# A change to a kernel

A Trainium2 kernel in raw Bass. Each change is traced through the code before it is run; then its result is given, and at the end why.

## The inputs

The reference program's inputs, by name, type and shape:

~~~text
L0_attn_x: float32 [4, 512, 256]
L0_attn_wq_codes: float32 [256, 2048]
L0_attn_wq_scales: float32 [8, 2048]
L0_attn_bq: float32 [2048]
L0_attn_wk_codes: float32 [256, 2048]
L0_attn_wk_scales: float32 [8, 2048]
L0_attn_bk: float32 [2048]
L0_attn_wv_codes: float32 [256, 2048]
L0_attn_wv_scales: float32 [8, 2048]
L0_attn_bv: float32 [2048]
L0_attn_wo_codes: float32 [2048, 256]
L0_attn_wo_scales: float32 [64, 256]
L0_attn_bo: float32 [256]
L0_ffn_W: float32 [256, 256]
L0_ffn_gate_w: float32 [8, 256]
L0_ffn_A: float32 [8, 16, 256]
L0_ffn_B: float32 [8, 256, 16]
L0_c: float32 [4, 256]
L0_wmod: float32 [256, 1536]
~~~

## The kernel

This version passes the check below. Parts that the changes do not touch are left out, as marked.

~~~python
import concourse.bass as bass
from concourse import mybir
from contextlib import ExitStack
def kernel_body(
    nc: bass.Bass,
    x: bass.AP,
    wq_codes: bass.AP,
    wq_scales: bass.AP,
    bq: bass.AP,
    wk_codes: bass.AP,
    wk_scales: bass.AP,
    bk: bass.AP,
# ... lines 13 to 25 left out
):
# ... lines 27 to 31 left out
    B, S, D = x.shape
    FEAT = wq_codes.shape[1]
    HD = 128
    P = 128
    PAIRS = FEAT // (2 * HD)
    PW = 2 * HD
    DC = D // P
    QT = S // P
    BLK = D // wq_scales.shape[0]
# ... lines 41 to 43 left out
    EXP, RANK = lora_a.shape[0], lora_a.shape[1]
# ... lines 45 to 50 left out
    NT = B * QT
    SCORE_SCALE = float(HD) ** -0.5
    assert D == 256 and S == 512 and ER == P and B == 4
    with ExitStack() as ctx:
# ... lines 55 to 63 left out
        x_nat, x_parts = sb_shared("x_nat", [P, NT, D], [P, 8, S])
        hT_hi = sb("hT_hi", [P, DC, B * S], f32r)
        hT_lo = sb("hT_lo", [P, DC, B * S], f32r)
        z, z_parts = sb_shared("z", [P, 2, QT, D], [P, 4, S])
        y_acc = sb("y_acc", [P, NT, D])
        wmod_1 = y_acc[:, 0:(GA - SA) * P * DC // D].rearrange("p t d -> p (t d)").rearrange("p (c n) -> p c n", c=DC)
# ... lines 70 to 95 left out
        ga_bo = sb("ga_bo", [P, 2, D])
        bv_wo = ga_bo[:, 0]
        bo_row = ga_bo[:, 0]
        ga_row = stage[:, 1:3].rearrange("p i n -> p (i n)").rearrange("p (b d) -> p b d", d=D)
# ... lines 100 to 109 left out
        gb_row, gb_parts = sb_shared("gb_row", [P, B, D], [P, 2, S])
        stats = sb("stats", [P, B, QT, 6])
        mv = sb("mv", [P, B, QT, 2])
# ... lines 113 to 122 left out
        wmod_2 = y_acc[:, 2 * QT:NT].rearrange("p t d -> p (t d)").rearrange("p (c n) -> p c n", c=DC)
        w_raw = stage[:, 4].rearrange("p (c d) -> p c d", c=O // P)
        a_raw = stage[:, 5, 0:D]
        g_raw = stage[0:EXP, 5, D:2 * D]
# ... lines 127 to 133 left out
        gate_rows_out = (ga_bo[0:B, 1], agT[:, :, :].rearrange("p c n -> p (c n)")[0:B, 0:D])
# ... lines 135 to 140 left out
        z_2 = h2T_a[:, 0].rearrange("p c (t d) -> p (c t) d", d=D)
# ... lines 142 to 148 left out
        from_x, from_z = halves_of(x_nat[:, :, :]), z[:, :, :, :].rearrange("p j t d -> p (j t d)").rearrange("p (i s) -> p i s", s=S)
# ... lines 150 to 175 left out
        logit = scratch[:, 6 * GT * EXP + NT * EXP:6 * GT * EXP + 2 * NT * EXP].rearrange("p (t e) -> p t e", e=EXP)
        wmat = scratch[:, 5 * GT * EXP:5 * GT * EXP + NT * EXP].rearrange("p (t e) -> p t e", e=EXP)
# ... lines 178 to 186 left out
        f_banks = [*score_ps[0:2], *y_ps, score_ps[2], score_ps[0], o_ps[0], ky_ps]
# ... lines 188 to 207 left out
        dense_mm, neg_ok = sem("dense_mm"), sem("neg_ok")
# ... lines 209 to 211 left out
        ln_step, ln_var, ln_rstd, z_ok = (sem(n) for n in ("ln_step", "ln_var", "ln_rstd", "z_ok"))
# ... lines 213 to 227 left out
        ag_mm, router_step, margin_ok, e2_ok, f_mm = (sem(n) for n in ("ag_mm", "router_step", "margin_ok", "e2_ok", "f_mm"))
        ag_ev, wmat_ok, wg_ok = sem("ag_ev"), sem("wmat_ok"), [sem(f"wg_ok{b}") for b in range(B)]
        hw_ok, hw_tr, hwT_ok, res_ok, stored = (sem(n) for n in ("hw_ok", "hw_tr", "hwT_ok", "res_ok", "stored"))
# ... lines 231 to 235 left out
        gate_dram = nc.dram_tensor("gate_rows", (B, 2, D), f32, kind="Internal").ap()
        mod_cols = wmod.rearrange("(c p) n -> p c n", p=P)
        CODES = dict(q=wq_codes, k=wk_codes, v=wv_codes, o=wo_codes)
# ... lines 239 to 290 left out
        def load_weights(queue, m, p):
            if m == "o":
                rows = CODES[m].rearrange("(h p) d -> p h d", p=P)
                queue.dma_start(codes[m][:, :, :], rows[:, bass.ds(2 * p, 2), :]).then_inc(ld_w[m], 16)
                for j in range(2):
                    start = 2 * NB * D * p + j * NB * D
                    src = bass.AP(SCALES[m].tensor, start, [[D, NB], [0, BLK], [1, D]])
# ... lines 298 to 305 left out
        def load_first(queue, m):
            if m == "o":
                rows = CODES[m].rearrange("(h p) d -> p h d", p=P)[:, 0:2]
            else:
                rows = CODES[m].rearrange("(c p) f -> p c f", p=P)[:, :, 0:PW]
            queue.dma_start(codes[m][:, :, :], rows).then_inc(ld_w_first[m], 16)
            if m == "o":
                for a in range(NB):
                    src = bass.AP(SCALES[m].tensor, a * D, [[0, BLK], [NB * D, 2], [1, PW]])
                    queue.dma_start(scales[m][BLK * a:BLK * (a + 1)], src).then_inc(ld_w_first[m], 16)
        def load_rows(queue, m):
            src = bass.AP(SCALES[m].tensor, 0, [[FEAT, NB], [NB * FEAT, 2], [1, PW]])
            queue.wait_ge(rows_zero, 1 + "kqv".index(m))
            queue.dma_start(scale_rows[m][0:NB], src).then_inc(ld_rows[m], 16)
        def first_scales(m):
            return {"q": o_ps[0], "k": o_ps[1], "v": score_ps[1]}[m][:, :].rearrange("p (c n) -> p c n", c=2)
        mod_banks = (ky_ps, qv_ps)
        half_banks = dict(q=(qv_ps, o_ps[0]), k=(ky_ps, o_ps[1]))
        def half_tokens(u):
            return slice(u * S // 2, (u + 1) * S // 2)
        block = ctx.enter_context(nc.Block())
        @block.sync
        def _(sp):
            sp.dma_start(c_raw[:, :], cond.rearrange("b (c p) -> (b c) p", p=P)).then_inc(ld_c, 16)
            first = x[0].rearrange("(p t) d -> p t d", p=P)
            sp.dma_start(x_nat[:, 0:2], first[:, 0:2]).then_inc(ld_x_first, 16)
            sp.dma_start(x_nat[:, 2:QT], first[:, 2:QT]).then_inc(ld_x[0], 16)
            sp.dma_start(wmod_1, mod_cols[:, :, 0:GA * P]).then_inc(ld_wmod, 16)
            def load_x(b):
                sp.dma_start(x_nat[:, b * QT:(b + 1) * QT], x[b].rearrange("(p t) d -> p t d", p=P)).then_inc(ld_x[b], 16)
            load_first(sp, "k")
            load_first(sp, "q")
            second = x[1].rearrange("(p t) d -> p t d", p=P)
            sp.dma_start(x_nat[:, QT:QT + 2], second[:, 0:2]).then_inc(ld_x1_first, 16)
            sp.dma_start(x_nat[:, QT + 2:2 * QT], second[:, 2:QT]).then_inc(ld_x[1], 16)
            load_first(sp, "v")
            load_x(2)
            load_first(sp, "o")
            load_x(3)
            sp.dma_start(wmod_2, mod_cols[:, :, GA * P:MODS * P]).then_inc(ld_wmod2, 16)
            def pair(p, first=False, last=False):
                for s in range(SPP - 1 if last else SPP):
                    n = SPP * p + s
                    par = s % 2
                    sp.wait_ge(pB_ok, QT * (n + 1))
                    for a in range(G):
                        for g in range(G):
                            sp.dma_start(flat(pT32[32 * g:32 * (g + 1), par, a]),
                                         flat(pB[32 * a:32 * (a + 1), par, g])).then_inc(p_land[par][a // 2], 16)
            pair(0, first=True)
            with sp.Fori(1, PAIRS - 1) as p:
                pair(p)
            pair(PAIRS - 1, last=True)
            for i in range(2 * B):
                sp.wait_ge(res_ok, i + 1)
                rows = out[i // 2].rearrange("(p t) d -> p t d", p=P)
                sp.dma_start(rows[:, 2 * (i % 2):2 * (i % 2) + 2], x_nat[:, 2 * i:2 * i + 2]).then_inc(stored, 16)
            sp.wait_ge(stored, 16 * 2 * B)
        @block.gpsimd
        def _(pool):
            pool.memset(ident[:, :], 0.0).then_inc(ident_0, 1)
            pool.wait_ge(ident_0, 1)
            pool.affine_select(out=ident[:, :], in_=ident[:, :], compare_op=ALU.not_equal, fill=1.0,
                               base=0, pattern=[[-1, P]], channel_multiplier=1).then_inc(ident_ok, 1)
            pool.memset(bv_wo, 0.0).then_inc(bv_zero, 1)
            pool.memset(minus_half[:, :], -0.5).then_inc(half_ok, 1)
            pool.memset(ones[:, :, :], 1.0).then_inc(half_ok, 1)
            pool.memset(minus_one[:, :], -1.0).then_inc(half_ok, 1)
            for e in range(EXP):
                pool.memset(iota8[:, :, e:e + 1], float(e)).then_inc(iota_ok, 1)
            pool.wait_ge(half_ok, 3)
            def inverse_std(i):
                pool.wait_ge(ln_var, i + 1)
                if i > 0:
                    pool.tensor_tensor(mv[:, i % B, :, 0], mv[:, i % B, :, 0], minus_one[:, :].to_broadcast([P, QT]),
                                       ALU.mult).then_inc(neg_ok, 1)
                pool.tensor_tensor(rstd[:, i % B], var_eps[:, i % B], minus_half[:, :].to_broadcast([P, QT]),
                                   ALU.pow).then_inc(ln_rstd, 1)
                if i > 0:
                    pool.wait_ge(ln_rstd, i + 1)
                    pool.wait_ge(neg_ok, i)
                    pool.tensor_tensor(shift[:, i % B], rstd[:, i % B], mv[:, i % B, :, 0], ALU.mult).then_inc(shift_ok, 1)
            def product(m, p):
                if isinstance(p, int) and p == 0:
                    pool.wait_ge(ld_w_first[m], LDW_FIRST)
                else:
                    pool.wait_ge(ld_w[m], LDW * p)
                if m == "q":
                    pool.wait_ge(wq_scaled, p)
                pool.tensor_tensor(w32[m][:, :, :], codes[m][:, :, :], scales[m][:, :, :], ALU.mult).then_inc(w_prod[m], 1)
            def parts(m, p, j):
                if m == "v":
                    cut, done = (slice(None), slice(None), slice(None)), p
                elif m == "o":
                    cut, done = (slice(None), j, slice(None)), 2 * p + 1 - j
                else:
                    cut, done = (slice(None), slice(None), slice(j * HD, (j + 1) * HD)), 2 * p + j
                pool.wait_ge(w_prod[m], p + 1)
                pool.tensor_tensor(w_hi[m][cut], w32[m][cut], one[:, 0:1].to_broadcast([P, PW]) if m == "o" else ones[:, 0:1].to_broadcast([P, 2, HD if m in "qk" else PW]), ALU.mult).then_inc(w_hi_ok[m], 1)
                pool.wait_ge(w_hi_ok[m], done + 1)
                pool.tensor_tensor(w_lo[m][cut], w32[m][cut], w_hi[m][cut].bitcast(f32), ALU.subtract).then_inc(w_ok[m], 1)
            def input_lo(b):
                for c in range(DC):
                    if b == 1 and c == 0:
                        pool.wait_ge(h_hi, 2)
                    elif b == 1:
                        pool.wait_ge(h1_hi, 1)
                    else:
                        pool.wait_ge(hb_hi, DC * (b - 2) + c + 1)
                    pool.tensor_tensor(hT_lo[:, c, tokens(b)], h32[b][:, c], hT_hi[:, c, tokens(b)].bitcast(f32),
                                       ALU.subtract).then_inc(h_lo, 1)
            def block_sums(m, p):
                w = w32[m]
                a11, a12, a21, a22 = w[:, 0, 0:HD], w[:, 1, 0:HD], w[:, 0, HD:PW], w[:, 1, HD:PW]
                pool.wait_ge(w_prod[m], p + 1)
                pool.tensor_tensor(s_sum(m, 1), a21, a22, ALU.add).then_inc(s_summed, 1)
                pool.tensor_tensor(s_sum(m, 3), a11, a21, ALU.subtract).then_inc(s_summed, 1)
                pool.wait_ge(s_summed, summed(m, p, 2))
                pool.tensor_tensor(s_sum(m, 2), s_sum(m, 1), a11, ALU.subtract).then_inc(s_summed, 1)
                pool.wait_ge(s_summed, summed(m, p, 3))
                pool.tensor_tensor(s_sum(m, 4), a12, s_sum(m, 2), ALU.subtract).then_inc(s_summed, 1)
            def both_parts(m, done, value, hi, lo, like):
                pool.tensor_tensor(hi, value, like, ALU.mult).then_inc(w_hi_ok[m], 1)
# ... lines 429 to 451 left out
            def input_mix_lo(pb, i):
                pool.wait_ge(t_high, T_HIGH[pb, i])
                if (pb, i) in T_READ_BY:
                    pool.wait_ge(t_subbed, T_SUBBED[T_READ_BY[pb, i]])
                pool.tensor_tensor(t_lo(pb, i), t_sum(pb, i), t_hi(pb, i).bitcast(f32), ALU.subtract).then_inc(t_ok, 1)
# ... lines 457 to 473 left out
            def gate(b):
                pool.wait_ge(y_ok, QT * (SPP * (PAIRS - 1) + SPB * (b + 1)))
                pool.wait_ge(ld_ga, 16)
                pool.tensor_tensor(y_acc[:, b * QT:(b + 1) * QT], y_acc[:, b * QT:(b + 1) * QT],
                                   ga_row[:, b:b + 1].to_broadcast([P, QT, D]), ALU.mult).then_inc(yg_ok[b], 1)
            def add_gated_bo(b):
# ... lines 480 to 484 left out
                pool.tensor_tensor(ga_bo[:, 1], ga_row[:, b], bo_row, ALU.mult).then_inc(ga_bo_ok, 1)
                pool.wait_ge(ga_bo_ok, b + 1)
                pool.tensor_tensor(x_nat[:, b * QT:(b + 1) * QT], x_nat[:, b * QT:(b + 1) * QT],
                                   ga_bo[:, 1:2].to_broadcast([P, QT, D]), ALU.add).then_inc(xb_ok[b], 1)
            def times_gb(b):
                pool.wait_ge(ffn_ev, 2)
                pool.wait_ge(ld_gb, 16)
                pool.tensor_tensor(w_gb[b], wT[:, :, :], gb_row[:, b:b + 1].to_broadcast([P, DC, O]), ALU.mult).then_inc(wg_ok[b], 1)
                pool.tensor_tensor(b_gb[b], bT[:, :], gb_row[:, b], ALU.mult).then_inc(wg_ok[b], 1)
            def first_pair():
                for s in range(SPP):
# ... lines 496 to 510 left out
                    elif s == 5:
                        block_sums("q", 1)
                        block_sums("k", 1)
                        input_mix_lo(0, 1)
                    elif s == 6:
                        input_mix_lo(0, 2)
# ... lines 517 to 521 left out
                    else:
                        v_weights_low(0)
                        parts_s23("q", 1)
                        parts_s23("k", 1)
                        input_mix_lo(0, 4)
                    if s == SPP - 1:
                        prob_low(s - 1, (s - 1) % 2)
                    elif s:
                        prob_low_by_tile(s - 1)
                input_mix_lo(0, 3)
                for m in "qk":
                    parts_22(m, 1)
            def v_weights_low(p):
                pool.wait_ge(w_hi_ok["v"], p + 2)
                pool.tensor_tensor(w_lo["v"][:, :, :], w32["v"][:, :, :], w_hi["v"][:, :, :].bitcast(f32),
                                   ALU.subtract).then_inc(w_ok["v"], 1)
            def pair(p, last=False):
                for s in range(SPP):
                    n = SPP * p + s
                    mixed = 2 * cycle(p, s // 4) + s % 4
                    if s == 0:
                        if not (isinstance(p, int) and p == 1):
                            product("o", p)
                        parts_s1("q", p)
                        parts_s1("k", p)
                        parts_s4("q", p)
                        parts_s4("k", p)
                    elif s < 3:
                        pool.wait_ge(y_mm, DC * (n - 2))
                        parts("o", p, 2 - s)
                    elif last:
                        if s == 3:
                            add_gated_bo(0)
                            add_gated_bo(1)
                        elif s == 4:
                            gate(0)
                            pool.wait_ge(x1_ok, 1)
                            add_gated_bo(2)
                        elif s == 5:
                            inverse_std(B)
                        elif s == 6:
                            gate(1)
                    elif s == 3:
                        product("v", p + 1)
                        product("q", p + 1)
                        if not (isinstance(p, int) and p == 1):
                            product("k", p + 1)
                    elif s == 4:
                        if isinstance(p, int) and p == 1:
                            input_mix_lo(1, 3)
                        block_sums("q", p + 1)
                        if isinstance(p, int) and p == 1:
                            input_mix_lo(1, 4)
                        block_sums("k", p + 1)
                        if isinstance(p, int) and p == 1:
                            input_mix_lo(1, 1)
                    elif s == 6:
                        pool.wait_ge(product_mm["k"], products(7, cycle(p, 1) + 1))
                        parts_s23("q", p + 1)
                    elif s == SPP - 1:
                        v_weights_low(p)
                        parts_s23("k", p + 1)
                        parts_22("q", p + 1)
                        parts_22("k", p + 1)
                    if s % 4 in (1, 2):
                        for m in "qk":
                            mixed_low(m, u3 if s % 4 == 1 else u2, mixed)
                    if isinstance(p, int) and p == 1 and s == 3:
                        prob_low(n - 1, 0, range(1))
                        product("k", p + 1)
                        prob_low(n - 1, 0, range(1, 2))
                        input_mix_lo(1, 2)
                        prob_low(n - 1, 0, range(2, 4))
                    elif not (last and s == SPP - 1):
                        prob_low(n - 1, (s - 1) % 2)
                    if s == 4 and not last:
                        pool.wait_ge(k_mm, SPP + 2 * cycle(p, 1) + 1)
                        parts_1("q", p + 1)
                        parts_1("k", p + 1)
            first_pair()
            pair(1)
            with pool.Fori(2, PAIRS - 1) as p:
                pair(p)
            pair(PAIRS - 1, last=True)
            N = SPP * PAIRS
            def weighted_rows(b):
                g = (0, 0, 0, 1)[b]
                pool.wait_ge(wmat_ok, g + 1)
                rows = lora[b].rearrange("p t (e r) -> p (t e) r", e=EXP)
                weights = wmat[:, b * QT:(b + 1) * QT].rearrange("p t e -> p (t e)")
                pool.tensor_tensor(rows, rows, weights.unsqueeze(2).to_broadcast([P, QT * EXP, RANK]), ALU.mult).then_inc(hw_ok, 1)
            def attended(b):
                pool.wait_ge(yg_ok[b], 1)
                pool.wait_ge(xb_ok[b], 1)
                rows = slice(b * QT, (b + 1) * QT)
                pool.tensor_tensor(x_nat[:, rows], y_acc[:, rows], x_nat[:, rows], ALU.add).then_inc(x1_ok, 1)
            attended(1)
            times_gb(0)
            add_gated_bo(3)
            inverse_std(B + 1)
            times_gb(1)
# ... lines 623 to 631 left out
        def _(act):
# ... lines 633 to 655 left out
            act.activation(z[:, 0, QT - 1], x_nat[:, QT - 1], ACT.Identity, bias=shift[:, 0, QT - 1:QT],
# ... lines 657 to 702 left out
            def normalise(b, tiles):
# ... lines 704 to 706 left out
                for t in tiles:
                    act.activation(z[:, b % 2, t], x_nat[:, b * QT + t], ACT.Identity, bias=shift[:, b, t:t + 1],
# ... lines 709 to 712 left out
            def ffn_normalise(b):
                act.wait_ge(shift_ok, B + b)
                for t in range(QT):
                    act.activation(z_2[:, t] if b == 2 else z[:, b % 2, t], x_nat[:, b * QT + t], ACT.Identity, bias=shift[:, b, t:t + 1],
# ... lines 717 to 735 left out
            def exps(n, s, tiles):
                for i in tiles:
                    act.wait_ge(max_ok, QT * n + i + 1)
                    if not isinstance(n, int) or n:
# ... lines 740 to 757 left out
            def first_cycle_step(p, s):
# ... lines 759 to 766 left out
                if isinstance(p, int) and p == 0:
                    input_mix_hi(0, 3)
                if isinstance(p, int) and p == 1 and s == 3:
# ... lines 770 to 781 left out
            def first_pair():
                for s in range(SPP):
# ... lines 784 to 790 left out
                    if s == 6:
                        act.wait_ge(gate_tr, 1)
                        for i in range(2):
                            act.activation(gate_rows_out[i], o_ps[0][0:B, i * D:(i + 1) * D], ACT.Copy).then_inc(gate_ev, 1)
# ... lines 795 to 853 left out
            def pair(p, last=False):
                for s in range(SPP):
# ... lines 856 to 872 left out
                    if t == 0:
# ... lines 874 to 876 left out
                        if isinstance(p, int) and p == 1 and s == 4:
# ... lines 878 to 897 left out
                    else:
# ... lines 899 to 903 left out
                        if last and s == 1:
                            act.wait_ge(ld_ga, 16)
                            act.wait_ge(bo_mm, 1)
                            act.activation(bo_row, first_ps["q"][:, 0:D], ACT.Copy).then_inc(bo_ok, 1)
# ... lines 908 to 913 left out
                    if last and s == 4:
                        act.dma_start(gb_row[:, :], bass.AP(gate_dram.tensor, D, [[0, P], [2 * D, B], [1, D]])).then_inc(ld_gb, 16)
                    if isinstance(p, int) and p == 1 and s in (1, 2):
# ... lines 917 to 921 left out
                    if last and s == 0:
# ... lines 923 to 925 left out
                        act.dma_start(ga_row[:, :], bass.AP(gate_dram.tensor, 0, [[0, P], [2 * D, B], [1, D]])).then_inc(ld_ga, 16)
# ... lines 927 to 934 left out
                    if last and 1 <= s <= B:
                        act.dma_start(x_nat[:, (s - 1) * QT:s * QT],
# ... lines 937 to 956 left out
            ffn_input_high(1)
            ffn_normalise(2)
            lora_out(1)
            ffn_input_high(2)
            ffn_normalise(3)
            lora_out(2)
            ffn_input_high(3)
            odds(0)
            lora_out(3)
            weighted_lora_out(0)
            weighted_lora_out(1)
            odds(1)
            for b in range(2, B):
                weighted_lora_out(b)
        @block.vector
        def _(dve):
            for m in "kqv":
                dve.memset(scale_rows[m], 0.0).then_inc(rows_zero, 1)
            dve.memset(block_rows, 0.0).then_inc(rows_zero, 1)
            dve.wait_ge(ident_ok, 1)
            dve.wait_ge(rows_zero, 4)
            dve.tensor_copy(block_rows[0:NB], ident[0:NB, 0:NB].unsqueeze(2).to_broadcast([NB, NB, BLK])).then_inc(block_ok, 1)
            dve.wait_ge(c_exped, 1)
            dve.tensor_scalar(c_exp[:, :], c_exp[:, :], 1.0, None, ALU.add).then_inc(silu_step, 1)
            dve.wait_ge(silu_step, 1)
            dve.reciprocal(c_exp[:, :], c_exp[:, :]).then_inc(silu_step, 1)
            dve.wait_ge(silu_step, 2)
            dve.tensor_tensor(c_silu[:, :], c_exp[:, :], qv_ps[:, 0:B * DC], ALU.mult).then_inc(silu_step, 1)
            steps = [0]
            def link(ins):
                steps[0] += 1
                ins.then_inc(ln_step, 1)
                dve.wait_ge(ln_step, steps[0])
            def row_statistics(b, t):
                dve.bn_stats(stats[:, b, t], x_nat[:, b * QT + t]).then_inc(ln_step, 1)
                steps[0] += 1
            def aggregate(b):
                dve.wait_ge(ln_step, steps[0])
                for t in range(QT):
                    dve.bn_aggr(mv[:, b, t], stats[:, b, t]).then_inc(ln_step, 1)
                steps[0] += QT
            def add_eps(b):
                dve.wait_ge(ln_step, steps[0])
                dve.tensor_scalar(var_eps[:, b], mv[:, b, :, 1], EPS, None, ALU.add).then_inc(ln_var, 1)
            def variances(b):
                aggregate(b)
                add_eps(b)
            def statistics(b):
                for t in range(QT):
                    row_statistics(b, t)
                variances(b)
            def normalise(i, tiles=range(QT)):
                b = i % B
                dve.wait_ge(ln_rstd, i + 1)
                for t in tiles:
                    dve.scalar_tensor_tensor(out=z[:, b % 2, t], in0=x_nat[:, b * QT + t], scalar=mv[:, b, t, 0:1],
                                             in1=rstd[:, b, t:t + 1].to_broadcast([P, D]), op0=ALU.subtract,
                                             op1=ALU.mult).then_inc(z_ok, 1)
            def input_hi(b, c):
                dve.wait_ge(h_ev, DC * b + c + 1)
                dve.tensor_copy(hT_hi[:, c, tokens(b)], h32[b][:, c]).then_inc(h_hi, 1)
            def input_lo(b, c):
                if c:
                    dve.wait_ge(h0_hi, 1)
                else:
                    dve.wait_ge(h_hi, 1)
                dve.tensor_tensor(hT_lo[:, c, tokens(b)], h32[b][:, c], hT_hi[:, c, tokens(b)].bitcast(f32),
                                  ALU.subtract).then_inc(h_lo, 1)
            def magnitude_guard(part):
                v = modT[:, :, :].rearrange("p (t k) b -> p t k b", t=2)[:, :, GA:GA + DC]
                tmp = [guard[:, i] for i in range(2)]
                if part == 0:
                    dve.wait_ge(mod_ok, 7)
                    dve.tensor_scalar(tmp[0], v, -1.0, None, ALU.mult).then_inc(guard_step, 1)
                elif part == 1:
                    dve.wait_ge(guard_step, 1)
                    dve.scalar_tensor_tensor(out=tmp[0], in0=tmp[0], scalar=0.25, in1=v, op0=ALU.max, op1=ALU.max).then_inc(guard_step, 1)
                elif part == 2:
                    dve.tensor_scalar(tmp[1], v, 0.0, 2.0, ALU.is_ge, ALU.mult).then_inc(guard_step, 1)
                else:
                    dve.wait_ge(guard_step, 3)
                    dve.scalar_tensor_tensor(out=v, in0=tmp[1], scalar=-1.0, in1=tmp[0], op0=ALU.add,
                                             op1=ALU.mult).then_inc(guard_ok, 1)
            for t in range(QT):
                if t % 2 == 0:
                    dve.wait_ge((ld_x_first, ld_x[0])[t // 2], 16)
                row_statistics(0, t)
            variances(0)
            dve.wait_ge(ln_rstd, 1)
            dve.scalar_tensor_tensor(out=shift[:, 0], in0=mv[:, 0, :, 0], scalar=-1.0, in1=rstd[:, 0], op0=ALU.mult,
                                     op1=ALU.mult).then_inc(shift0_ok, 1)
            normalise(0, range(QT - 1))
            def first_product(m):
                dve.wait_ge(ld_w_first[m], 16)
                dve.wait_ge(rows_mm[m], 1)
                dve.scalar_tensor_tensor(out=w32[m][:, :, :], in0=codes[m][:, :, :], scalar=SCORE_SCALE if m == "q" else 1.0,
                                         in1=first_scales(m), op0=ALU.mult, op1=ALU.mult).then_inc(w_prod[m], 1)
# ... lines 1054 to 1066 left out
            def half_low(m, u):
                dve.wait_ge((half_hi, {"q": q_hi_ok, "k": k_hi_ok}[m])[u], (first_half(m), 1)[u])
                hi, lo = {"q": (q_hi, q_lo), "k": (k_hi, k_lo)}[m]
                dve.scalar_tensor_tensor(out=lo[:, half_tokens(u)], in0=half_banks[m][u][:, 0:S // 2],
                                         scalar=bias[:, "qk".index(m), 0:1], in1=hi[:, half_tokens(u)].bitcast(f32), op0=ALU.add,
                                         op1=ALU.subtract).then_inc((half_lo, {"q": q_ok, "k": k_ok}[m])[u], 1)
            def q_low(count, head, bank=qv_ps):
                dve.wait_ge(q_hi_ok, count)
                dve.scalar_tensor_tensor(out=q_lo[:, :], in0=bank[:, :], scalar=bias[:, 0, head], in1=q_hi[:, :].bitcast(f32),
                                         op0=ALU.add, op1=ALU.subtract).then_inc(q_ok, 1)
            def k_low(count, head, bank=ky_ps):
                dve.wait_ge(k_hi_ok, count)
                dve.scalar_tensor_tensor(out=k_lo[:, :], in0=bank[:, :], scalar=bias[:, 1, head], in1=k_hi[:, :].bitcast(f32),
                                         op0=ALU.add, op1=ALU.subtract).then_inc(k_ok, 1)
            def mixed_sum(m, src, i, what, count, head):
                dve.wait_ge(product_mm[m], products(i, count))
                dve.wait_ge(kept_ok[m], kept(what, count))
                dve.scalar_tensor_tensor(out=src[m], in0=mix_ps[m][:, :], scalar=bias[:, "qk".index(m), head], in1=src[m],
                                         op0=ALU.add, op1=ALU.add).then_inc(mix_sum, 1)
# ... lines 1086 to 1111 left out
            def bv_through_wo(p, heads=range(2)):
                dve.wait_ge(w_prod["o"], p + 1)
                for j in heads:
                    bv_j = bias[:, 2, bass.ds(2 * p + j, 1)]
                    if isinstance(p, int) and p == 0 and j == 0:
# ... lines 1117 to 1119 left out
                    dve.scalar_tensor_tensor(out=bv_wo, in0=w32["o"][:, j], scalar=bv_j, in1=bv_wo,
                                             op0=ALU.mult, op1=ALU.add).then_inc(bv_ok, 1)
            def y_view(t, banks):
                return banks[t // 2][:, (t % 2) * D:(t % 2 + 1) * D]
            def y_add(n, b, ring, fresh, banks=y_ps, tiles=range(QT)):
                dve.wait_ge(inv_ok, n + 1)
                for t in tiles:
                    if t % 2 == 0:
                        dve.wait_ge(y_mm, DC * n + t // 2 + 1)
                    rows = y_acc[:, b * QT + t]
                    if fresh:
                        dve.tensor_scalar(rows, y_view(t, banks), inv_sum[:, ring, t:t + 1], None, ALU.mult).then_inc(y_ok, 1)
                    else:
                        dve.scalar_tensor_tensor(out=rows, in0=y_view(t, banks), scalar=inv_sum[:, ring, t:t + 1], in1=rows,
                                                 op0=ALU.mult, op1=ALU.add).then_inc(y_ok, 1)
# ... lines 1135 to 1139 left out
            def gate(b):
                dve.wait_ge(ld_ga, 16)
                dve.wait_ge(y_ok, QT * (SPP * (PAIRS - 1) + SPB * (b + 1)))
                dve.tensor_tensor(y_acc[:, b * QT:(b + 1) * QT], y_acc[:, b * QT:(b + 1) * QT],
                                  ga_row[:, b:b + 1].to_broadcast([P, QT, D]), ALU.mult).then_inc(yg_ok[b], 1)
            def attended(b):
                dve.wait_ge(yg_ok[b], 1)
                dve.wait_ge(xb_ok[b], 1)
                rows = slice(b * QT, (b + 1) * QT)
                dve.tensor_tensor(x_nat[:, rows], y_acc[:, rows], x_nat[:, rows], ALU.add).then_inc(x1_ok, 1)
# ... lines 1150 to 1165 left out
            def turn(p, s, i):
                n = SPP * p + s
                early = isinstance(p, int) and p == 0
# ... lines 1169 to 1255 left out
            def pair(p, last=False):
                for s in range(SPP):
# ... lines 1258 to 1262 left out
                    if isinstance(p, int) and p == 1 and s == 4:
# ... lines 1264 to 1281 left out
                    for i in range(QT):
                        if i == QT - 1 and isinstance(p, int) and p == 1 and s == 0:
# ... lines 1284 to 1293 left out
                    if isinstance(p, int) and p == 1 and s == 3:
# ... lines 1295 to 1300 left out
                    elif t == 3:
                        q_low(SPP + 2 * now + 1, head_at(p, s + 1), first_ps["q"])
                        k_low(SPP + 2 * now + 1, head_at(p, s + 1), first_ps["k"])
                    v_low(n + 2, batch_of(nxt) % 2, nxt % 2)
                    y_add(n - 2, batch_of(s - 2), (s - 2) % 4, isinstance(p, int) and p == 1 and s == 0)
            first_pair()
            pair(1)
            with dve.Fori(2, PAIRS - 1) as p:
                pair(p)
            pair(PAIRS - 1, last=True)
            N = SPP * PAIRS
            chained = [0]
            def chain(ins):
                chained[0] += 1
                ins.then_inc(router_step, 1)
                dve.wait_ge(router_step, chained[0])
            def wide(v):
                return v.unsqueeze(2).to_broadcast([P, v.shape[1], EXP])
            def router(g):
                batches = GROUPS[g]
                gt = QT * len(batches)
                tiles = slice(batches[0] * QT, batches[0] * QT + gt)
                cand_, hot1_, hot2_, masked_, iota_ = (t[:, 0:gt] for t in (cand, hot1, hot2, masked, iota8))
                def row(i):
                    return top[:, i, 0:gt]
                def first_greatest(src, most, hot):
                    chain(dve.tensor_reduce(most, src, AX.X, ALU.max))
                    chain(dve.tensor_tensor(cand_, src, wide(most), ALU.is_equal))
                    chain(dve.scalar_tensor_tensor(out=cand_, in0=cand_, scalar=-float(EXP), in1=iota_,
                                                   op0=ALU.mult, op1=ALU.add))
                    chain(dve.tensor_reduce(row(7), cand_, AX.X, ALU.min))
                    chain(dve.tensor_tensor(hot, cand_, wide(row(7)), ALU.is_equal))
                dve.wait_ge(ag_ev, QT * (batches[-1] + 1))
                logits = logit[:, tiles]
                first_greatest(logits, row(0), hot1_)
                chain(dve.scalar_tensor_tensor(out=masked_, in0=hot1_, scalar=-3.0e38, in1=logits,
                                               op0=ALU.mult, op1=ALU.add))
                first_greatest(masked_, row(1), hot2_)
                dve.tensor_tensor(row(3), row(1), row(0), ALU.subtract).then_inc(margin_ok, 1)
                dve.wait_ge(e2_ok, g + 1)
                chain(dve.tensor_scalar(row(5), row(4), 1.0, None, ALU.add))
                chain(dve.reciprocal(row(6), row(5)))
                chain(dve.tensor_scalar(row(5), row(6), LORA_ALPHA, None, ALU.mult))
                chain(dve.tensor_tensor(row(6), row(5), row(4), ALU.mult))
                chain(dve.tensor_tensor(hot1_, hot1_, wide(row(5)), ALU.mult))
                chain(dve.tensor_tensor(hot2_, hot2_, wide(row(6)), ALU.mult))
                dve.tensor_tensor(wmat[:, tiles], hot1_, hot2_, ALU.add).then_inc(wmat_ok, 1)
            def residual(b):
                for i in range(2 * b, 2 * b + 2):
                    dve.wait_ge(f_mm, i + 1)
                    dve.tensor_tensor(x_nat[:, 2 * i:2 * i + 2], f_banks[i][:, :].rearrange("p (t d) -> p t d", t=2),
                                      x_nat[:, 2 * i:2 * i + 2], ALU.add).then_inc(res_ok, 1)
            dve.wait_ge(iota_ok, EXP)
            o_low_last(N - 1)
            y_add(N - 3, B - 2, 1, False)
            o_low(N, to=(q_hi, q_lo))
            y_add(N - 2, B - 1, 3, False)
            dve.wait_ge(y_ok, QT * (N - 1))
            y_add(N - 1, B - 1, 2, False, y_end)
            dve.wait_ge(x1_ok, 3)
            statistics(2)
            gate(B - 1)
            attended(B - 1)
            statistics(B - 1)
            router(0)
            router(1)
            residual(0)
            for b in range(1, B):
                residual(b)
        @block.tensor
        def _(pe):
            def three(dst, a, b_, first, last, joins=False):
                (a_hi, a_lo), (b_hi, b_lo) = a, b_
                pe.matmul(dst, a_hi, b_hi, start=first, stop=False, skip_group_check=joins)
                pe.matmul(dst, a_hi, b_lo, start=False, stop=False, skip_group_check=joins)
                return pe.matmul(dst, a_lo, b_hi, start=False, stop=last, skip_group_check=joins)
            def keep_busy(count, bank):
                for i in range(count):
                    pe.transpose(bank[:, (i % QT) * P:(i % QT + 1) * P], ident[:, :], ident[:, :])
            pe.wait_ge(ident_ok, 1)
            keep_busy(4, score_ps[0])
            pe.wait_ge(ld_c, 16)
            pe.transpose(qv_ps[:, 0:B * DC], c_raw[:, :], ident[0:B * DC, 0:B * DC]).then_inc(c_tr, 1)
            keep_busy(6, score_ps[0])
            def spread_rows(m):
                pe.wait_ge(block_ok, 1)
                pe.wait_ge(ld_rows[m], 16)
                for c in range(2):
                    ins = pe.matmul(first_scales(m)[:, c], block_rows[:, :, :].rearrange("a b q -> a (b q)"), scale_rows[m][:, c],
                                    start=True, stop=True)
                ins.then_inc(rows_mm[m], 1)
            spread_rows("k")
            spread_rows("q")
            keep_busy(10, score_ps[0])
            for t in (0, 3, 1, 2):
                if t < QT - 1:
                    pe.wait_ge(z_ok, t + 1)
                else:
                    pe.wait_ge(z_act_ok, 1)
                for u in range(DC):
                    ins = pe.transpose(INPUT_BANKS[0][u][:, t * P:(t + 1) * P], z[:, 0, t, u * P:(u + 1) * P], ident[:, :])
                    if t == 2:
                        ins.then_inc(h_tr, 1)
            pe.wait_ge(silu_step, 3)
            silu = c_silu[:, :].rearrange("p (b c) -> p c b", c=DC)
            pe.wait_ge(ld_wmod, 16)
            for u in range(DC):
                for i, j in enumerate((SA + u, CA + u)):
                    for c in range(DC):
                        ins = pe.matmul(mod_banks[u][:, i * B:(i + 1) * B], wmod_1[:, c, j * P:(j + 1) * P], silu[:, c],
                                        start=(c == 0), stop=(c == DC - 1))
                ins.then_inc(mod_mm, 1)
            def transpose_input(b):
                pe.wait_ge(zin_ok, QT * b)
                banks = INPUT_BANKS[b]
                for c in range(DC):
# ... lines 1417 to 1440 left out
            def product(dst, m, i, b, first):
# ... lines 1442 to 1447 left out
                if i in (1, 2, 3):
                    rows = (slice(None), 0 if i == 1 else 1, tokens(b + 1 if i == 3 else b))
                    inputs = hT_hi[rows], hT_lo[rows]
# ... lines 1451 to 1489 left out
            def out_project(t, j, banks=y_ps, of=(o_hi, o_lo)):
                cut = (slice(None), slice(t * P, (t + 1) * P))
                ins = three(banks[t // 2][:, (t % 2) * D:(t % 2 + 1) * D], (of[0][cut], of[1][cut]),
# ... lines 1493 to 1505 left out
            def bo_everywhere():
                pe.wait_ge(bv_ok, 2 * PAIRS)
                pe.matmul(first_ps["q"][:, 0:D], one[:, 0:1].to_broadcast([P, P]), bv_wo, start=True, stop=True).then_inc(bo_mm, 1)
# ... lines 1509 to 1515 left out
                for c in range(DC):
                    at = c * (ER + EXP)
                    pe.transpose(first_ps["q"][:, at:at + ER], a_raw[:, c * P:(c + 1) * P], ident[:, :])
                    ins = pe.transpose(first_ps["q"][:, at + ER:at + ER + EXP], g_raw[:, c * P:(c + 1) * P], ident[0:EXP, 0:EXP])
                ins.then_inc(ffn_tr, 1)
            def ffn_lora_weights():
                pe.wait_ge(ld_b, 16 * (O // P))
                for r in range(O // P):
                    ins = pe.transpose(first_ps["k"][:, r * P:(r + 1) * P], b_raw[:, r].rearrange("p e r -> p (e r)"), ident[:, :])
                ins.then_inc(ffn_tr, 1)
            def ffn_input(b):
                pe.wait_ge(zb_ok, QT * (b + 1))
                for c in range(DC):
                    if b:
                        pe.wait_ge(ag_ev, QT * (b - 1) + 2 * c + 2)
                    bank = (qv_ps, ky_ps)[c]
                    for t in range(QT):
                        rows = z_2[:, t] if b == 2 else z[:, b % 2, t]
                        ins = pe.transpose(bank[:, t * P:(t + 1) * P], rows[:, c * P:(c + 1) * P], ident[:, :])
                    ins.then_inc(z2_tr, 1)
            def lora_rows(b):
                pe.wait_ge(z2_ev, DC * (b + 1))
                for t in range(QT):
                    for c in range(DC):
                        ins = pe.matmul(ag_view(b, t // 2)[:, t % 2], h2T[b][:, c, t * P:(t + 1) * P], agT[:, c],
                                        start=(c == 0), stop=(c == DC - 1))
                    if t % 2:
                        ins.then_inc(ag_mm, 1)
            def f_tile(b, k):
                return f_banks[2 * b + k // 2][:, (k % 2) * D:(k % 2 + 1) * D]
            def dense(b, half, tiles=None):
                pe.wait_ge(wg_ok[b], 2)
                for k in tiles or range(2 * half, 2 * half + 2):
                    for c in range(DC):
                        ins = pe.matmul(f_tile(b, k), h2T[b][:, c, k * P:(k + 1) * P], w_gb[b][:, c],
                                        start=(c == 0 and k % 2 == 0), stop=False)
                ins.then_inc(dense_mm, 1)
            def lora_transpose(b):
                pe.wait_ge(hw_ok, b + 1)
                if b:
                    pe.wait_ge(hwT_ok, b)
                for t in range(QT):
                    ins = pe.transpose(hwT_bank(b)[:, t * P:(t + 1) * P], lora[b][:, t], ident[:, :])
                ins.then_inc(hw_tr, 1)
            def lora_add(b):
                pe.wait_ge(hwT_ok, b + 1)
                for k in range(QT):
                    ins = pe.matmul(f_tile(b, k), hwT[b][:, k * P:(k + 1) * P], b_gb[b], start=False, stop=(k % 2 == 1))
                    if k % 2:
                        ins.then_inc(f_mm, 1)
            def scores(p, s, q_and_k):
                n = SPP * p + s
                first = isinstance(p, int) and p == 0
                for ready, count in q_and_k:
                    pe.wait_ge(ready, count)
                for i in range(QT):
                    if first and s == 0:
                        if i % 2 == 0:
                            pe.wait_ge((half_lo, q_ok)[i // 2], (first_half("q"), 1)[i // 2])
                        if i == 1:
                            pe.wait_ge(w_prod["v"], 1)
                    else:
                        pe.wait_ge(exp_ok, QT * (n - 1) + i + 1)
                        if i == 2 and not (first and s < SPP - 1):
                            pe.wait_ge(v_lo_ok, n + 1)
                        if i == 3 and not (first and s < 3):
                            pe.wait_ge(y_ok, QT * (n - 2))
                    cut = (slice(None), slice(i * P, (i + 1) * P))
                    three(score_ps[i][:, :], (q_hi[cut], q_lo[cut]), (k_hi[:, :], k_lo[:, :]),
                          True, True).then_inc(s_mm, 1)
            def out_projection(p, s):
                n = SPP * p + s
                j = HEADS[(s - 2) % SPP]
                pe.wait_ge(o_hi_ok, n - 1)
                if s == 2:
                    pe.wait_ge(w_ok["o"], 2 * p + 2)
                for t in range(2):
                    rows, o_cut = y_ps[0][:, t * D:(t + 1) * D], (slice(None), slice(t * P, (t + 1) * P))
                    pe.matmul(rows, o_hi[o_cut], w_hi["o"][:, j], start=(t == 0), stop=False)
                    pe.matmul(rows, o_hi[o_cut], w_lo["o"][:, j], start=False, stop=False)
                pe.wait_ge(o_ok, n - 1)
                for t in range(2):
                    rows, o_cut = y_ps[0][:, t * D:(t + 1) * D], (slice(None), slice(t * P, (t + 1) * P))
                    ins = pe.matmul(rows, o_lo[o_cut], w_hi["o"][:, j], start=False, stop=(t == 1))
                ins.then_inc(y_mm, 1)
                pe.wait_ge(exp_ok, QT * (n + 1))
                for t in range(2, QT):
                    out_project(t, j)
            def next_v(p, s):
                next_v_tile(p, s, 0)
                next_v_tile(p, s, 1).then_inc(v_mm, 1)
            def next_v_tile(p, s, t):
                n, nxt = SPP * p + s, (s + 1) % SPP
                if t == 0:
                    if s == SPP - 1:
                        pe.wait_ge(w_ok["v"], p + 2)
                    pe.wait_ge(exp_ok, QT * n + 3)
                return project_v(batch_of(nxt), nxt % 2, tiles=range(t, t + 1))
            def weighted_ready(p, s):
                n = SPP * p + s
                pe.wait_ge(v_lo_ok, n - s % 2)
                if not (isinstance(p, int) and p == 0 and s < 3):
                    pe.wait_ge(o_ok, n - 2)
            def first_outputs(p, s):
# ... lines 1620 to 1622 left out
                weighted(n - 2, s % 2, batch_of(s - 2) % 2, j, isinstance(p, int) and p == 0)
# ... lines 1624 to 1805 left out
            pe.wait_ge(res_ok, 1)
# ... lines 1807 to 1832 left out
~~~

## The check

Each version is built for the chip and then run in the instruction-level simulator with its race detector on. The run must end, and the outputs must be finite and agree with the reference within bounds. A version can fail by a data race, a semaphore race, a deadlock, NaN or inf, wrong values, a read of memory that it has not written, or a refusal by the build. The simulator fills memory that was never written with NaN and refuses most reads of bytes that still belong to an earlier tile. The race detector takes semaphore waits and drains, with what follows from them, as order. Queue order serves between TensorE's matmuls and transposes, except in the row-tile case below; on another engine it does not order a compute instruction's write after an earlier compute instruction's read, whatever the distance. It also counts as data races, when nothing orders them, two engines on one PSUM bank and 32-partition quadrant, reads included; two matmuls from different row tiles of one tiling mode into one bank and quadrant; and two Pool instructions in which different Q7 cores both read or both write the same 16 partitions, the cores being counted from each operand's start partition. A wait on an engine's compute instruction covers its earlier compute instructions. Most reads of SBUF or PSUM bytes last written under another tensor's name are refused, padding included.

## Change 1, to the kernel above

~~~diff
--- before.py
+++ after.py
@@ -356,11 +356,15 @@
             with sp.Fori(1, PAIRS - 1) as p:
                 pair(p)
             pair(PAIRS - 1, last=True)
-            for i in range(2 * B):
+            for i in range(2 * B - 1):
                 sp.wait_ge(res_ok, i + 1)
                 rows = out[i // 2].rearrange("(p t) d -> p t d", p=P)
                 sp.dma_start(rows[:, 2 * (i % 2):2 * (i % 2) + 2], x_nat[:, 2 * i:2 * i + 2]).then_inc(stored, 16)
-            sp.wait_ge(stored, 16 * 2 * B)
+            for t in (QT - 2, QT - 1):
+                sp.wait_ge(res_ok, 2 * B + t - (QT - 2))
+                rows = out[B - 1].rearrange("(p t) d -> p t d", p=P)
+                sp.dma_start(rows[:, t], x_nat[:, NT - QT + t]).then_inc(stored, 16)
+            sp.wait_ge(stored, 16 * (2 * B + 1))
         @block.gpsimd
         def _(pool):
             pool.memset(ident[:, :], 0.0).then_inc(ident_0, 1)
@@ -1346,7 +1350,7 @@
                 chain(dve.tensor_tensor(hot2_, hot2_, wide(row(6)), ALU.mult))
                 dve.tensor_tensor(wmat[:, tiles], hot1_, hot2_, ALU.add).then_inc(wmat_ok, 1)
             def residual(b):
-                for i in range(2 * b, 2 * b + 2):
+                for i in range(2 * b, min(2 * b + 2, 2 * B - 1)):
                     dve.wait_ge(f_mm, i + 1)
                     dve.tensor_tensor(x_nat[:, 2 * i:2 * i + 2], f_banks[i][:, :].rearrange("p (t d) -> p t d", t=2),
                                       x_nat[:, 2 * i:2 * i + 2], ALU.add).then_inc(res_ok, 1)
@@ -1367,6 +1371,10 @@
             residual(0)
             for b in range(1, B):
                 residual(b)
+            for t in range(2):
+                dve.wait_ge(f_mm, 2 * B + t)
+                dve.tensor_tensor(x_nat[:, NT - 2 + t], f_banks[2 * B - 1][:, t * D:(t + 1) * D],
+                                  x_nat[:, NT - 2 + t], ALU.add).then_inc(res_ok, 1)
         @block.tensor
         def _(pe):
             def three(dst, a, b_, first, last, joins=False):
@@ -1561,7 +1569,7 @@
                 pe.wait_ge(hwT_ok, b + 1)
                 for k in range(QT):
                     ins = pe.matmul(f_tile(b, k), hwT[b][:, k * P:(k + 1) * P], b_gb[b], start=False, stop=(k % 2 == 1))
-                    if k % 2:
+                    if k % 2 or b == B - 1 and k == QT - 2:
                         ins.then_inc(f_mm, 1)
             def scores(p, s, q_and_k):
                 n = SPP * p + s
~~~

### Trace

1. The diff, hunk by hunk.
   - sync tail: the loop of eight stores becomes seven. Two single-tile stores of `x_nat[:, NT - QT + t]` follow, on `res_ok`, `stored` and `out[B - 1]`. The last wait becomes `16 * (2 * B + 1)`.
   - vector `residual`: the upper bound becomes `min(2 * b + 2, 2 * B - 1)`. This touches `f_mm`, `f_banks`, `x_nat`, `res_ok`.
   - vector tail: two new adds, each reading half of `f_banks[2 * B - 1]`, wait on `f_mm` and increment `res_ok`.
   - tensor `lora_add`: a further `f_mm` increment for `b == B - 1 and k == QT - 2`.

2. Constants. `assert D == 256 and S == 512 and ER == P and B == 4` gives QT = 512 / 128 = 4 and NT = 16. So 2B = 8, 2B - 1 = 7 and QT - 2 = 2.

3. Sync tail: do the waits match the increments? The loop runs i = 0..6, waiting `res_ok` >= 1..7. Then t = 2 waits 8 + 2 - 2 = 8, and t = 3 waits 9. On the vector engine `residual` gives i = 0,1 then 2,3 then 4,5. For b = 3 the range is (6, min(8, 7)), so only i = 6, and seven increments result. The new loop adds two, for a total of 9. Every target is reachable, and one engine makes all the printed increments in order.

4. Sync tail: is `stored` right? Seven stores plus two make nine, each incrementing by 16, so 144. The wait is 16 * 9 = 144. It is the full total, so no partial completion of several DMAs can meet it early. This closes.

5. Sync tail: are the indices and shapes right? For t = 2, `x_nat[:, NT - QT + t]` is tile 14, and for t = 3 tile 15. The destination `rows[:, t]` of `out[3]` is [128, 256], matching the source [128, 256]. The seventh store, i = 6, covers `rows[:, 0:2]` from `x_nat[:, 12:14]`. Tiles 12 to 15 are each stored once. The vector adds write `NT - 2 + t` = 14 at `res_ok` 8 and 15 at `res_ok` 9, which are exactly the waits in front of their stores. This closes.

6. Vector `residual`: i = 6 waits `f_mm` >= 7 and reads `f_banks[6]`. By hand, `lora_add` for b = 0..2 increments at k = 1 and k = 3, so `f_mm` reaches 6. For b = 3 it increments at k = 1 (7), k = 2 (8) and k = 3 (9). Value 7 therefore comes from `f_tile(3, 1)`, the second half of `f_banks[6]`, as that add needs. After value 7 the PE works in `f_banks[7]`, a different entry. The list `[*score_ps[0:2], *y_ps, score_ps[2], score_ps[0], o_ps[0], ky_ps]` gives index 6 = `o_ps[0]` and index 7 = `ky_ps`, since `y_ps` supplies two entries (`banks[t // 2]` for four tiles). This closes.

7. Vector tail, t = 0. It waits `dve.wait_ge(f_mm, 2 * B + t)`, that is 8, met by the matmul k = 2 of b = 3. It then reads `f_banks[7][:, 0:256]`, which is `ky_ps` columns 0 to 255 on all 128 partitions. Is the sum complete there? `dense` puts two matmuls into each tile before `lora_add`, and the matmul at k = 2 is the last printed addition to `f_tile(3, 2)`. The Trainium skill's PSUM page allows a synchronised read of a partial sum in the middle of a group, so the `stop=False` on k = 2 does not by itself spoil the value. The values in columns 0 to 255 are final.

8. Vector tail, t = 0 against the PE. What does the PE do right after k = 2? The loop goes straight on to k = 3:
   `pe.matmul(f_tile(b, k), hwT[b][:, k * P:(k + 1) * P], b_gb[b], start=False, stop=(k % 2 == 1))`
   Its target is `f_tile(3, 3)` = `f_banks[2 * 3 + 1][:, 256:512]`, which is again `ky_ps`, columns 256 to 511. One tile is 256 fp32 = 1 KiB, and both halves fill one 2 KiB bank. Both instructions use partitions 0 to 127, so all four quadrants are shared.

9. Does anything order that read and that write? Between k = 2 and k = 3 `lora_add` has no `pe.wait_ge`; its only printed waits stand before the loop. The vector add of t = 0 waits only for 8, and k = 3 gives 9. No semaphore runs from the vector add back to the k = 3 matmul, and none runs from the k = 3 matmul to the t = 0 add. The first could be supplied only by a wait inside the loop, and the loop is printed whole.

10. Do disjoint columns save it? The Trainium skill's PSUM page states that a TensorE write and a VectorE read on one bank and quadrant collide even at disjoint columns, and that the guard has to be by bank and quadrant. The check counts two engines on one bank and quadrant as a data race, reads included. Before the change the add for i = 7 waited for `f_mm` 8, which then came from k = 3, so no matmul of that bank remained. The added increment moved value 8 ahead of the k = 3 write.

11. Vector tail, t = 1. It waits `f_mm` >= 9, after k = 3, and reads columns 256 to 511 of `ky_ps`. Nothing printed in `lora_add` follows k = 3. The operands, [128, 256] fp32 with one PSUM input and one SBUF input, are legal for the vector engine. The two adds touch different `x_nat` tiles. This closes.

12. The tail calls of `lora_add` and `dense` lie in omitted lines. A call for b = 3 has to exist, since 9 is reachable only through it, and within that call k = 3 directly follows k = 2.

13. Weighing. Store counts, semaphore totals and indices agree, so neither a deadlock nor wrong tiles are expected. The fault is the first new vector add, which reads `ky_ps` while the k = 3 matmul into the same bank and quadrants is unordered with it. The missing order holds on every schedule. The forecast is a data race reported on the PSUM bank `ky_ps`.

Verdict before the run: it fails with a data race (chance of passing: 4 in 100).

### Result

The version failed with a data race.

~~~text
PsumBankConflict: PSUM bank conflict (core 0): DVE READ(ky) and the earlier PE WRITE(ky) both use PSUM bank 5, partitions 0-31, and nothing orders them: the earlier instruction is PE instruction #4017 and engine DVE is only synchronized with PE instructions through #4016.
Prior Instruction I-6980 :  PE Matmult out=[dt.float32@ky_set+256:[[512, 128], [1, 256]]] in=[dt.float32@stage_set+2816:[[4096, 128], [1, 256]], dt.float32@y_acc_set+3968:[[4096, 128], [1, 128]]] start_tensor_calc=False stop_tensor_calc=True tile_size=(128, 128) tile_position=(0, 0)  update:S[f_mm]++1
Current Instruction I-4481 : DVE TensorTensor wait:S[f_mm]>=8 out=[dt.float32@x_nat_set+3584:[[4096, 128], [1, 256]]] in=[dt.float32@ky_set:[[512, 128], [1, 256]], dt.float32@x_nat_set+3584:[[4096, 128], [1, 256]]] op=AluOpType.add  update:S[res_ok]++1
~~~

## Trying a fix

Steps 8 to 10 found this. PE #4017, writing `ky_set+256`, is the k = 3 matmul; #4016 is k = 2. The DVE add into `x_nat_set+3584`, tile 14, waits only for `f_mm` 8. It needs 9, after the bank's last matmul.

~~~diff
--- before.py
+++ after.py
@@ -1373,5 +1373,5 @@
                 residual(b)
             for t in range(2):
-                dve.wait_ge(f_mm, 2 * B + t)
+                dve.wait_ge(f_mm, 2 * B + 1)
                 dve.tensor_tensor(x_nat[:, NT - 2 + t], f_banks[2 * B - 1][:, t * D:(t + 1) * D],
                                   x_nat[:, NT - 2 + t], ALU.add).then_inc(res_ok, 1)
~~~

Both adds now wait for `f_mm` 9, which k = 3 of batch 3 supplies, so both PE writes to `ky` come before either read. The added increment stays, 9 is reachable, and the PE needs nothing from these adds in the printed lines. The two adds and two stores stay split, with `res_ok` 8 and 9 and `stored` 144. A second fault hidden in the split stores or in left-out lines is the remaining, small risk. Chance of passing: 94 in 100.

The patched version passed the check.

The run confirms that waiting for `f_mm` 9 in both adds removes the conflict; it was not run on a chip. The patch cures the fault and keeps the split adds and stores. It gives up the overlap of the tile 14 add with the last matmul, so no printed line waits for the extra `f_mm` increment in particular. Another place to mend is that increment: with `if k % 2:` restored, the waits of both adds would have to be changed to 8, since 9 would no longer be reached.

## Why change 1 failed

The rule comes from the check and the Trainium skill's PSUM page: two engines on one bank and 32-partition quadrant need an order, even at disjoint columns. Before the change, one wait for the bank's last matmul covered both halves.

A chip would be harmed when the two accesses overlap: that page measured a TensorE write against a VectorE read raising `PSUM_COLLISION`, with colliding reads mostly returning wrong data. This kernel on a chip: not run.

The trace in hindsight. Steps 8 to 10 decided it, and they hold: the message names the pair they describe, and the patched version passed once the first add waited for the later matmul. Steps 3, 4 and 6 also hold on a recount, with `res_ok` 9, `stored` 144 and `f_mm` 9, and the patch left those totals alone. Step 6 took two entries in `y_ps` from `banks[t // 2]`, since its definition is left out; the message's `ky` confirms that index 7 is `ky_ps`. Step 12 rested on omitted calls of `lora_add`, and the message shows that the matmul k = 3 for b = 3 ran.

To carry over. When a semaphore increment is moved earlier so that a reader can start on half of a PSUM bank, check whether any later matmul that is not ordered after the read writes that bank in the same quadrants; disjoint columns do not separate the two engines.
